# A change to a kernel

A Trainium2 kernel in raw Bass. Each change is traced through the code before it is run; then its result is given, and at the end why.

## The inputs

From the reference program:

~~~python
kernel_name = 'mk_prb_d1_jaxref_r4_9d6eb3'
_drawn_inputs = setup_inputs
def setup_inputs(seed: int=0):
    np.random.seed(seed)
    _w = jnp.asarray
    def _L0_attn_setup():
        import jax, jax.numpy as jnp
        import numpy as np
        N_HEAD = 16
        MA_K = 0.02
        LEAKY_SLOPE = 0.02
        NEG_INF = -1000000000.0
        def _heads(t, H):
            B, T, C = t.shape
            return t.reshape(B, T, H, C // H).transpose(0, 2, 1, 3)
        key = jax.random.key(seed)
        k1, k2, k3, k4 = jax.random.split(key, 4)
        B, T, C = (2, 512, 256)
        x = jax.random.normal(k1, (B, T, C), dtype=jnp.float32)
        s = 1.0 / np.sqrt(C)
        W_attn = jax.random.normal(k2, (C, 2 * C), dtype=jnp.float32) * s
        W_k2 = jax.random.normal(k3, (C, C), dtype=jnp.float32) * s
        W_proj = jax.random.normal(k4, (C, C), dtype=jnp.float32) * s
        return {'x': x, 'W_attn': W_attn, 'W_k2': W_k2, 'W_proj': W_proj}
    _L0_attn_in = _L0_attn_setup()
    def _L0_ffn_setup():
        import jax, jax.numpy as jnp
        import numpy as np
        DIM = 256
        def _reference_tuple_inner(x, W_r, W_k, W_v, mu_r, mu_k):
            B, T, C = x.shape
            x_prev = jnp.concatenate([jnp.zeros((B, 1, C), x.dtype), x[:, :-1, :]], axis=1)
            xr = mu_r * x + (1.0 - mu_r) * x_prev
            xk = mu_k * x + (1.0 - mu_k) * x_prev
            r = jax.nn.sigmoid(jnp.einsum('btc,dc->btd', xr, W_r))
            k = jnp.einsum('btc,dc->btd', xk, W_k)
            k_act = jnp.square(jax.nn.relu(k))
            out = r * jnp.einsum('btc,dc->btd', k_act, W_v)
            new_state = x[:, -1, :]
            return (out, new_state)
        key = jax.random.key(seed)
        ks = jax.random.split(key, 6)
        B, T, C = (8, 512, DIM)
        x = jax.random.normal(ks[0], (B, T, C), dtype=jnp.float32)
        s = 1.0 / np.sqrt(C)
        W_r = jax.random.uniform(ks[1], (C, C), jnp.float32, -s, s)
        W_k = jax.random.uniform(ks[2], (C, C), jnp.float32, -s, s)
        W_v = jax.random.uniform(ks[3], (C, C), jnp.float32, -s, s)
        mu_r = jax.random.uniform(ks[4], (C,), jnp.float32)
        mu_k = jax.random.uniform(ks[5], (C,), jnp.float32)
        return {'x': x, 'W_r': W_r, 'W_k': W_k, 'W_v': W_v, 'mu_r': mu_r, 'mu_k': mu_k}
    _L0_ffn_in = _L0_ffn_setup()
    _d = {'L0_attn_x': _L0_attn_in['x'], 'L0_attn_W_attn': _L0_attn_in['W_attn'], 'L0_attn_W_k2': _L0_attn_in['W_k2'], 'L0_attn_W_proj': _L0_attn_in['W_proj'], 'L0_ffn_W_r': _L0_ffn_in['W_r'], 'L0_ffn_W_k': _L0_ffn_in['W_k'], 'L0_ffn_W_v': _L0_ffn_in['W_v'], 'L0_ffn_mu_r': _L0_ffn_in['mu_r'], 'L0_ffn_mu_k': _L0_ffn_in['mu_k']}
    _x0 = _d['L0_attn_x']
    _d['L0_attn_x'] = jax.random.normal(jax.random.fold_in(jax.random.key(seed), 1), (4, 2048, 256), dtype=_x0.dtype)
    del _x0
    return _d
def setup_inputs(seed=0):
    import zlib
    import numpy as np
    out = dict(_drawn_inputs(seed))
    spreads = {}
    factors = {'L0_attn_W_k2': 64.0,
     'L0_ffn_W_r': 8.0,
     'L0_ffn_W_k': 8.0,
     'L0_ffn_W_v': 8.0,
     'L0_ffn_mu_r': 8.0,
     'L0_ffn_mu_k': 8.0,
     'L0_attn_W_attn': 8.0,
     'L0_attn_W_proj': 6.532}
    for name, (base, spread) in spreads.items():
        noise = np.random.default_rng([zlib.crc32(name.encode()), seed]).standard_normal(out[name].shape)
        drawn = base * np.exp(spread * noise) if base else spread * noise
        out[name] = jnp.asarray(drawn.astype(out[name].dtype))
    for name, factor in factors.items():
        out[name] = (out[name] * factor).astype(out[name].dtype)
    return out
~~~

## The kernel

This version passes the check below. Parts that the changes do not touch are left out, as marked.

~~~python
import concourse.bass as bass
from concourse import mybir
from contextlib import ExitStack
FP32 = mybir.dt.float32
BF16 = mybir.dt.bfloat16
ALU = mybir.AluOpType
ACT = mybir.ActivationFunctionType
AX = mybir.AxisListType
B, T, C = 4, 2048, 256
H = 16
D = C // H
P = 128
CB = C // P
CH = 512
# ... lines 15 to 17 left out
TPB = T // P
QH = 4
QPB = H // QH
NQ = B * QPB
# ... lines 22 to 30 left out
START = 16
# ... lines 32 to 45 left out
def project_stage(nc, ap, scr):
    with ExitStack() as ctx:
        def sb(name, shape, dt=FP32):
            return ctx.enter_context(nc.sbuf_tensor(name, shape, dt))
        def sem(name):
            return ctx.enter_context(nc.semaphore(name))
# ... lines 52 to 67 left out
        ident = sb("p_ident", [P, P])
# ... lines 69 to 82 left out
        bank = [ctx.enter_context(nc.psum_tensor(f"pbank{i}", [P, CH], FP32)) for i in range(8)]
# ... lines 84 to 131 left out
        with nc.Block() as block:
# ... lines 133 to 143 left out
            def _(pool):
                nc.gpsimd.memset(zrow[:, :], 0.0).then_inc(zeroed, 1)
                nc.gpsimd.memset(ident[:, :], 0.0).then_inc(consts, 1)
# ... lines 147 to 150 left out
                nc.gpsimd.affine_select(out=ident[:, :], in_=ident[:, :], compare_op=ALU.not_equal, fill=1.0,
# ... lines 152 to 174 left out
            def _(pe):
                pe.wait_ge(w_loaded, 16 * 7)
                pe.wait_ge(consts, 5)
                for i in range(3):
                    for k in range(CB):
                        for m in range(CB):
                            last = nc.tensor.transpose(bank[CB * i + k][:, P * m:P * (m + 1)],
                                                       w_ffn[i][:, m, P * k:P * (k + 1)], ident[:, :])
# ... lines 183 to 205 left out
        with nc.Block() as block:
            @block.vector
            def _(dve):
# ... lines 209 to 262 left out
                with dve.Fori(0, B - 1) as b:
# ... lines 264 to 266 left out
            def _(pe):
                def transpose_chunk(c, n):
                    pe.wait_ge(xn_done, START + n * TPC + TPC)
                    pe.wait_ge(relu_done, START + n * 2)
                    for k in range(CB):
                        for j in range(TPC):
                            last = nc.tensor.transpose(bank[k][:, P * j:P * (j + 1)],
                                                       xn[c % 2][:, j, P * k:P * (k + 1)], ident[:, :])
# ... lines 275 to 322 left out
                with pe.Fori(0, B - 1) as b:
# ... lines 324 to 326 left out
            def _(act):
# ... lines 328 to 363 left out
                with act.Fori(0, B - 1) as b:
# ... lines 365 to 367 left out
            def _(pool):
                with pool.Fori(0, B) as b:
                    for c in range(CPB):
                        n = b * CPB + c
                        pool.wait_ge(xn_done, START + n * TPC + TPC)
                        pool.wait_ge(v_stored[c % 2], START + (b * 2 + c // 2) * 16 * QPB)
# ... lines 374 to 391 left out
            def _(sp):
                def rows(dram, n):
                    return dram[at(n * CH, CH), :].rearrange("(j p) c -> p j c", p=P)
                with sp.Fori(0, B) as b:
                    for c in range(CPB):
# ... lines 397 to 401 left out
                        for qd in range(QPB):
                            sp.dma_start(scr.v[at(b * QPB + qd), ts, :].rearrange("a (j p) w -> p (a j) w", p=P),
# ... lines 404 to 408 left out
                        for m in range(4):
                            sp.wait_ge(low_done, START + n * 4 + m + 1)
                            dst = scr.q if m < 2 else scr.k
                            for half in range(2):
                                sp.dma_start(
                                    dst[at(b * QPB + 2 * (m % 2) + half), :, :, ts].rearrange("a s r t -> (a r) s t"),
# ... lines 415 to 419 left out
                for i in range(2):
                    sp.wait_ge(xn_stored[i], START + NC // 2 * 16)
                    sp.wait_ge(v_stored[i], START + NC // 2 * 16 * QPB)
# ... lines 423 to 426 left out
def attention_stage(nc, scr):
    NK = T // P
    BUFS = 3
# ... lines 430 to 451 left out
    with ExitStack() as ctx:
        def sb(name, shape, dt=FP32):
            return ctx.enter_context(nc.sbuf_tensor(name, shape, dt))
        def sem(name):
            return ctx.enter_context(nc.semaphore(name))
# ... lines 457 to 466 left out
        ident = sb("a_ident", [P, P], BF16)
# ... lines 468 to 489 left out
        with nc.Block() as block:
# ... lines 491 to 500 left out
            def _(pool):
                nc.gpsimd.memset(ident[:, :], 0.0).then_inc(consts, 1)
# ... lines 503 to 505 left out
                nc.gpsimd.affine_select(out=ident[:, :], in_=ident[:, :], compare_op=ALU.not_equal, fill=1.0,
# ... lines 507 to 511 left out
        def steps(eng, step):
            step(0, 0, True, False)
            with eng.Fori(0, (NQ - 1) // BUFS) as r:
                for s in range(1, BUFS + 1):
                    step(r, s, True, True)
            step(NQ // BUFS, NQ % BUFS, False, True)
        def filled(r, s):
            return r + s // BUFS + 1
        with nc.Block() as block:
            @block.sync
            def _(sp):
# ... lines 523 to 545 left out
                def step(r, s, more):
                    n = r * BUFS + s
                    sp.wait_ge(pv_done, START + (n - 1) * NB)
                    if more:
                        load(n + 1, (s + 1) % BUFS)
                    for c in range(CPB - 1):
                        store(n, c)
                    rows(n, s % BUFS)
                    store(n, CPB - 1)
# ... lines 555 to 557 left out
                with sp.Fori(0, (NQ - 1) // BUFS - 1) as r:
                    for s in range(1, BUFS + 1):
                        step(r, s, True)
                for s in range(1, BUFS + 1):
                    step((NQ - 1) // BUFS - 1, s, s < BUFS)
# ... lines 563 to 567 left out
            def _(pe):
                def peak(r, s, w):
# ... lines 570 to 577 left out
                    if diag:
                        last = nc.tensor.matmul(dst[:, wd - P:wd], ident[:, :], mask_qk[:, :], start=False, stop=True)
                    last.then_inc(peak_scored, 1)
                def turn(r, s):
# ... lines 582 to 586 left out
                    for i in range(NS):
                        last = nc.tensor.transpose(dst[0:NK * QH, P * i:P * (i + 1)], npart[:, i, :], ident[:, :])
                    last.then_inc(peak_scored, 1)
                def scores(r, s, b, half):
# ... lines 591 to 597 left out
                    for e in range(2):
# ... lines 599 to 601 left out
                        if diag:
                            last = nc.tensor.matmul(dst[:, e, 0:P], ident[:, :], mask_kq[:, :],
# ... lines 604 to 619 left out
                def step(r, s, peaks, main):
                    if peaks:
                        pe.wait_ge(q_loaded[s % BUFS], START + 16 * 2 * RQ * filled(r, s))
                    if not main:
                        for w in range(len(units)):
                            peak(r, s, w)
                        turn(r, s)
                        return
                    pe.wait_ge(m_loaded[(s - 1) % BUFS], START + 16 * NS * filled(r, s - 1))
                    pe.wait_ge(v_loaded[(s - 1) % BUFS], START + 16 * VQ * filled(r, s - 1))
                    done = 0
                    for b in range(NB):
                        todo = quota[b] - done if peaks else 0
                        gap = [todo // 3 + (todo % 3 > x) for x in range(3)]
                        for x in range(3):
                            if x < 2:
                                scores(r, s, b, x)
                            elif b > 0:
                                product(r, s, b - 1)
                            for _ in range(gap[x]):
                                peak(r, s, done)
                                done += 1
                        if peaks and b == turn_at:
                            turn(r, s)
                    product(r, s, NB - 1)
                pe.wait_ge(consts, BUFS + 7)
                steps(pe, step)
            @block.scalar
            def _(act):
                def step(r, s, peaks, main):
                    if not main:
                        return
                    m = r * BUFS + s - 1
                    for b, (c, j) in enumerate(blocks):
                        wd = CH - cut(c, j)
                        act.wait_ge(pv_done, START + m * NB + b - PAIRS + 1)
                        for half in range(2):
                            p = prob[(2 * (NB * (s - 1) + b) + half) % (2 * PAIRS)]
                            act.wait_ge(scored, START + m * 2 * NB + 2 * b + half + 1)
                            nc.scalar.activation(p[:, :, 0:wd], score[half][:, :, 0:wd], ACT.Exp,
                                                 scale=SCALE).then_inc(exp_done, 1)
                        if c and j == 0:
                            copy_sums(m, c - 1, b)
                    copy_sums(m, CPB - 1, NB)
# ... lines 664 to 667 left out
                steps(act, step)
            @block.vector
            def _(dve):
                def step(r, s, peaks, main):
                    if not peaks:
                        return
                    n = r * BUFS + s
                    for w, u in enumerate(units):
                        i, h, seg = u
                        dve.wait_ge(peak_scored, START + n * NU + w + 1)
                        if w == 0:
                            dve.wait_ge(nmax_done, START + n * 5)
                        nc.vector.tensor_reduce(pmax[:, NK * h + i, seg:seg + 1],
                                                slot[(NU * s + w) % SLOTS][:, 0:width(u)], AX.X,
                                                ALU.max).then_inc(peak_read, 1)
                    dve.wait_ge(peak_read, START + n * NU + NU - 1)
                    nc.vector.tensor_reduce(nmax[:, :], pmax[:, :, :], AX.X, ALU.max, negate=True
                                            ).then_inc(nmax_done, 1)
                    dve.wait_ge(nmax_done, START + n * 5 + 1)
                    nc.vector.tensor_copy(npart[:, 0, :], nmax[:, :]).then_inc(nmax_done, 1)
                    dve.wait_ge(nmax_done, START + n * 5 + 2)
                    nc.vector.tensor_tensor(nrest[:, :], nmax[:, :], npart[:, 0, :], ALU.subtract
                                            ).then_inc(nmax_done, 1)
                    dve.wait_ge(nmax_done, START + n * 5 + 3)
                    nc.vector.tensor_copy(npart[:, 1, :], nrest[:, :]).then_inc(nmax_done, 1)
                    dve.wait_ge(nmax_done, START + n * 5 + 4)
                    nc.vector.tensor_tensor(npart[:, 2, :], nrest[:, :], npart[:, 1, :], ALU.subtract
                                            ).then_inc(nmax_done, 1)
                    dve.wait_ge(peak_scored, START + n * NU + NU)
                    back = (s - 1) % BUFS
                    fills = r + (s - 1) // BUFS + 1
                    dve.wait_ge(m_loaded[back], START + 16 * NS * fills)
                    nc.vector.tensor_copy(mrow[:, :, :].rearrange("p s t -> p (s t)"),
                                          slot[(NU * s + NU - 1) % SLOTS][:, :].bitcast(BF16)[0:NK * QH, 0:NS * P]
                                          ).then_inc(peak_read, 1)
                dve.wait_ge(consts, BUFS + 7)
                steps(dve, step)
def mix_stage(nc, ap, scr):
    TILES = 2
    NI = TILES * B
    STEPS = TPB // TILES
    GH = P // D
    LOADS = 5 + GH
    with ExitStack() as ctx:
        def sb(name, shape, dt=FP32):
            return ctx.enter_context(nc.sbuf_tensor(name, shape, dt))
        def sem(name):
            return ctx.enter_context(nc.semaphore(name))
        w_proj = sb("w_proj", [P, CB, C])
        ident = sb("m_ident", [P, P])
        strict = sb("strict", [P, P])
        own = sb("own", [P, H])
        yraw = [sb(f"yraw{i}", [P, QPB, TILES * P]) for i in range(B)]
# ... lines 721 to 730 left out
        am = [sb(f"am{i}", [P, QPB, QH, P]) for i in range(2)]
        snew = [sb(f"snew{i}", [P, C]) for i in range(2)]
        y2t = [sb(f"y2t{i}", [P, QPB * P]) for i in range(2)]
# ... lines 734 to 737 left out
        abank = [ctx.enter_context(nc.psum_tensor(f"abank{i}", [P, QH, P], FP32)) for i in range(QPB)]
        ybank = ctx.enter_context(nc.psum_tensor("ybank", [P, CH], FP32))
        zbank = ctx.enter_context(nc.psum_tensor("zbank", [P, CH], FP32))
        obank = ctx.enter_context(nc.psum_tensor("obank", [P, QPB, P], FP32))
        kbank = ctx.enter_context(nc.psum_tensor("kbank", [P, CH], FP32))
        consts = sem("m_consts")
        zeroed = [sem(f"m_zeroed{i}") for i in range(B)]
        w_loaded = sem("m_w_loaded")
        loop_sems = []
        def loop_sem(name):
            loop_sems.append(sem(name))
            return loop_sems[-1]
        loaded = [loop_sem(f"m_loaded{i}") for i in range(B)]
        yt_done = loop_sem("m_yt")
        den_done = loop_sem("m_den")
        y_done = loop_sem("m_y")
        e_done = loop_sem("m_e")
        kt_done = loop_sem("m_kt")
        kat_done = loop_sem("m_kat")
        a_done = loop_sem("m_a")
        am_done = loop_sem("m_am")
        i_done = loop_sem("m_i")
        yi_done = loop_sem("m_yi")
        o_done = loop_sem("m_o")
        y2t_done = loop_sem("m_y2t")
        s_done = loop_sem("m_s")
        snew_done = loop_sem("m_snew")
        state_done = loop_sem("m_state")
        z_done = loop_sem("m_z")
        ysum_done = loop_sem("m_ysum")
        w_done = loop_sem("m_w")
        ysumt_done = loop_sem("m_ysumt")
        p_done = loop_sem("m_p")
        out_done = loop_sem("m_out")
        stored = [loop_sem(f"m_stored{i}") for i in range(2)]
        CONSTS = 5 + 4 + B
        with nc.Block() as block:
            @block.sync
            def _(sp):
                def load(r, b):
                    col = slice(r * TILES * P, (r + 1) * TILES * P) if isinstance(r, int) \
                        else bass.ds(r * (TILES * P), TILES * P)
                    row = r * (TILES * P) + b * T
                    def tokens(dram, first):
                        return dram[at(first, TILES * P), :].rearrange("(i p) c -> p i c", p=P)
                    sp.dma_start(yraw[b][:, :, :], scr.y[QPB * b:QPB * (b + 1), :, col].rearrange("q p t -> p q t")
                                 ).then_inc(loaded[b], 16)
                    sp.dma_start(ka[b][:, :, :], tokens(scr.ka, row)).then_inc(loaded[b], 16)
                    sp.dma_start(vnext[b][:, :, :], tokens(scr.xn, row + 1)).then_inc(loaded[b], 16)
                    sp.dma_start(qa[b][:, :, :], scr.qa[b, :, :, col].rearrange("k p t -> p k t")
                                 ).then_inc(loaded[b], 16)
                    for h in range(GH):
                        rows = slice(D * h, D * (h + 1))
                        sp.dma_start(qexp[b][rows, :, h, :], scr.qa[b, :, rows, col].rearrange("k p t -> p k t")
                                     ).then_inc(loaded[b], 16)
                    sp.dma_start(res[b][:, :, :], tokens(scr.res, row)).then_inc(loaded[b], 16)
                def store(r, k):
                    m = r * NI + k
                    row = (r * TILES + k // B) * P
                    sp.wait_ge(out_done, START + m + 1)
                    sp.dma_start(ap["out"][k % B, at(row, P), :], outt[k % 2][:, :]).then_inc(stored[k % 2], 16)
                for s in loop_sems:
                    sp.sem_inc(s, START)
                sp.dma_start(w_proj[:, :, :], ap["w_proj"].rearrange("(k p) n -> p k n", p=P)).then_inc(w_loaded, 16)
                for b in range(B):
                    sp.wait_ge(zeroed[b], 1)
                    load(0, b)
                with sp.Fori(0, STEPS - 1) as r:
                    for k in range(NI):
                        store(r, k)
                        if k >= NI - B:
                            load(r + 1, k % B)
                for k in range(NI):
                    store(STEPS - 1, k)
                for i in range(2):
                    sp.wait_ge(stored[i], START + STEPS * NI // 2 * 16)
            @block.tensor
            def _(pe):
                def span(k):
                    return slice(P * (k // B), P * (k // B + 1))
                def turn(r, k):
# ... lines 819 to 834 stand in the diff
                    for a in range(QPB):
                        pe.wait_ge(am_done, START + m * QPB - QPB + a + 1)
                        g, h0 = a * QH // GH, a * QH % GH
                        nc.tensor.matmul(abank[a][:, :, :], kat[k % 2][:, g, :],
                                         qexp[k % B][:, g, h0:h0 + QH, span(k)],
                                         start=True, stop=True).then_inc(a_done, 1)
                def carried(r, k):
                    m = r * NI + k
                    pe.wait_ge(state_done, START + m - B + 1)
                    pe.wait_ge(kat_done, START + m + 1)
                    pe.wait_ge(snew_done, START + m)
                    for g in range(CB):
                        last = nc.tensor.matmul(kbank[:, P * g:P * (g + 1)], qa[k % B][:, g, span(k)],
                                                state[k % B][:, P * g:P * (g + 1)], start=True, stop=True)
                    last.then_inc(i_done, 1)
                def apply(r, k):
                    m = r * NI + k
                    pe.wait_ge(y2t_done, START + m)
                    pe.wait_ge(e_done, START + m + 1)
                    pe.wait_ge(am_done, START + m * QPB + QPB)
                    for a in range(QPB):
                        for j in range(QH):
                            last = nc.tensor.matmul(obank[PAD * j:PAD * (j + 1), a, :], e[k % 2][:, QH * a + j, :],
                                                    am[k % 2][:, a, j, :], start=True, stop=True)
                    last.then_inc(o_done, 1)
                def turn_back(r, k):
                    m = r * NI + k
                    pe.wait_ge(y2t_done, START + m + 1)
                    pe.wait_ge(ysumt_done, START + m)
                    for q in range(QPB):
                        last = nc.tensor.transpose(zbank[:, P * q:P * (q + 1)], y2t[k % 2][:, P * q:P * (q + 1)],
                                                   ident[:, :])
                    last.then_inc(z_done, 1)
                def update(r, k, more):
                    m = r * NI + k
                    pe.wait_ge(yi_done, START + m + 1)
                    pe.wait_ge(kat_done, START + m + 1 + more)
                    for g in range(CB):
                        last = nc.tensor.matmul(kbank[:, C + P * g:C + P * (g + 1)],
# ... lines 874 to 880 stand in the diff
                        last = nc.tensor.transpose(
# ... lines 882 to 913 stand in the diff
                nc.gpsimd.memset(strict[:, :], 1.0).then_inc(consts, 1)
                nc.gpsimd.memset(own[:, :], 1.0).then_inc(consts, 1)
                for i in range(2):
                    nc.gpsimd.memset(e[i][:, :, :], 0.0).then_inc(consts, 1)
                pool.wait_ge(consts, 5)
                nc.gpsimd.affine_select(out=ident[:, :], in_=ident[:, :], compare_op=ALU.not_equal, fill=1.0,
                                        base=0, pattern=[[-1, P]], channel_multiplier=1).then_inc(consts, 1)
                nc.gpsimd.affine_select(out=strict[:, :], in_=strict[:, :], compare_op=ALU.is_gt, fill=0.0,
                                        base=0, pattern=[[1, P]], channel_multiplier=-1).then_inc(consts, 1)
                rows = own[:, :].rearrange("p (g h) -> p g h", g=CB)
                nc.gpsimd.affine_select(out=rows, in_=rows, compare_op=ALU.is_ge, fill=0.0,
                                        base=0, pattern=[[0, CB], [-D, GH]], channel_multiplier=1).then_inc(consts, 1)
                pool.wait_ge(consts, 8)
                nc.gpsimd.affine_select(out=rows, in_=rows, compare_op=ALU.is_ge, fill=0.0,
                                        base=D - 1, pattern=[[0, CB], [D, GH]],
                                        channel_multiplier=-1).then_inc(consts, 1)
                for b in range(B):
                    nc.gpsimd.memset(state[b][:, :], 0.0).then_inc(consts, 1)
                for b in (2, 3):
                    nc.gpsimd.memset(qexp[b][:, :, :, :], 0.0).then_inc(zeroed[b], 1)
                def error(r, k):
                    m = r * NI + k
                    pool.wait_ge(loaded[k % B], START + r * (16 * LOADS) + 16 * LOADS)
                    pool.wait_ge(y_done, START + m + 1)
                    pool.wait_ge(s_done, START + m - 1)
                    nc.gpsimd.tensor_tensor(e[k % 2][:, :, 0:D], y[k % 2][:, :, :],
                                            vnext[k % B][:, k // B, :].rearrange("p (h d) -> p h d", d=D),
                                            ALU.subtract).then_inc(e_done, 1)
                def keep(r, k):
                    m = r * NI + k
                    pool.wait_ge(i_done, START + m + 1)
                    pool.wait_ge(snew_done, START + m + 1)
                    nc.gpsimd.tensor_tensor(state[k % B][:, :], state[k % B][:, :], snew[k % 2][:, :],
                                            ALU.add).then_inc(state_done, 1)
                pool.wait_ge(consts, CONSTS)
                error(0, 0)
                with pool.Fori(0, STEPS - 1) as r:
                    for k in range(NI):
                        error(r + (k + 1) // NI, (k + 1) % NI)
                        keep(r, k)
                for k in range(NI):
                    if k < NI - 1:
                        error(STEPS - 1, k + 1)
                    keep(STEPS - 1, k)
            @block.scalar
            def _(act):
                def turned(r, k):
                    m = r * NI + k
                    act.wait_ge(kt_done, START + m + 1)
                    act.wait_ge(a_done, START + m * QPB - QPB)
                    nc.scalar.activation(kat[k % 2][:, :, :].rearrange("p g t -> p (g t)"), kbank[:, 0:C],
                                         ACT.Copy).then_inc(kat_done, 1)
                def back(r, k):
                    m = r * NI + k
                    act.wait_ge(o_done, START + m + 1)
                    act.wait_ge(z_done, START + m - 1)
                    nc.scalar.activation(y2t[k % 2][:, :], obank[:, :, :].rearrange("p q t -> p (q t)"),
                                         ACT.Copy).then_inc(y2t_done, 1)
                def both(r, k):
                    m = r * NI + k
                    act.wait_ge(w_done, START + m + 1)
# ... lines 975 to 990 stand in the diff
                    m = r * NI + k
                    dve.wait_ge(yt_done, START + m + 1)
                    sums = ybank[:, :].rearrange("p (h w) -> p h w", w=PAD)
                    nc.vector.reciprocal(den[k % 2][:, :], sums[:, :, D]).then_inc(den_done, 1)
                    dve.wait_ge(den_done, START + m + 1)
                    dve.wait_ge(yi_done, START + m - 1)
                    dve.wait_ge(e_done, START + m - 1)
                    nc.vector.tensor_tensor(y[k % 2][:, :, :], sums[:, :, 0:D],
                                            den[k % 2][:, :].unsqueeze(2).to_broadcast([P, H, D]),
                                            ALU.mult).then_inc(y_done, 1)
                def masks(r, k):
                    m = r * NI + k
                    dve.wait_ge(o_done, START + m - 1)
                    for a in range(QPB):
                        dve.wait_ge(a_done, START + m * QPB + a + 1)
                        nc.vector.tensor_tensor(am[k % 2][:, a, :, :], abank[a][:, :, :],
                                                strict[:, :].unsqueeze(1).to_broadcast([P, QH, P]),
                                                ALU.mult).then_inc(am_done, 1)
                def carried(r, k):
                    m = r * NI + k
                    dve.wait_ge(i_done, START + m + 1)
                    dve.wait_ge(y_done, START + m + 1)
                    dve.wait_ge(ysum_done, START + m - 1)
                    nc.vector.tensor_tensor(yi[k % 2][:, :, :], kbank[:, 0:C].rearrange("p (h d) -> p h d", d=D),
                                            y[k % 2][:, :, :], ALU.add).then_inc(yi_done, 1)
                def total(r, k):
                    m = r * NI + k
                    dve.wait_ge(z_done, START + m + 1)
                    dve.wait_ge(yi_done, START + m + 1)
                    dve.wait_ge(w_done, START + m - 1)
# ... lines 1021 to 1027 stand in the diff
                    nc.vector.tensor_tensor(snew[k % 2][:, :].rearrange("p (h d) -> p h d", d=D),
# ... lines 1029 to 1057 stand in the diff
    scr = Scratch(nc)
    project_stage(nc, ap, scr)
    attention_stage(nc, scr)
    mix_stage(nc, ap, scr)
_INS = ['L0_attn_x', 'L0_attn_W_attn', 'L0_attn_W_k2', 'L0_attn_W_proj', 'L0_ffn_W_r', 'L0_ffn_W_k',
        'L0_ffn_W_v', 'L0_ffn_mu_r', 'L0_ffn_mu_k']
_OUTS = [((B, T, C), 'float32')]
def kernel(**inputs):
    import numpy as _np
    import concourse.bacc as _bacc
    from concourse import mybir as _mybir
    from concourse.bass_utils import run_bass_kernel_spmd as _run
    nc = _bacc.Bacc("TRN2", target_bir_lowering=False, num_devices=1)
    arrays, args = {}, []
    for name in _INS:
        a = _np.ascontiguousarray(inputs[name])
        arrays[f"in_{name}_dram"] = a
        args.append(nc.dram_tensor(f"in_{name}_dram", a.shape, _mybir.dt.from_np(a.dtype), kind="ExternalInput").ap())
    for i, (shape, dtype) in enumerate(_OUTS):
        dt = _mybir.dt.from_np(_np.dtype(dtype))
        args.append(nc.dram_tensor(f"out_{i}_dram", shape, dt, kind="ExternalOutput").ap())
    build(nc, *args)
    r = _run(nc, [arrays], core_ids=[0])
    got = tuple(r.results[0][f"out_{i}_dram"] for i in range(len(_OUTS)))
    return got[0]
~~~

## The check

Each version is built for the chip and then run in the instruction-level simulator with its race detector on. The run must end, and the outputs must be finite and agree with the reference within bounds. A version can fail by a data race, a semaphore race, a deadlock, NaN or inf, wrong values, a read of memory that it has not written, or a refusal by the build. The simulator fills memory that was never written with NaN and refuses most reads of bytes that still belong to an earlier tile.

## Change 1, to the kernel above

~~~diff
--- before.py
+++ after.py
@@ -819,16 +819,16 @@
                     m = r * NI + k
                     b = k % B
                     pe.wait_ge(loaded[b], START + r * (16 * LOADS) + 16 * LOADS)
-                    pe.wait_ge(out_done, START + m - 1)
-                    for q in range(QPB):
-                        last = nc.tensor.transpose(ybank[:, P * q:P * (q + 1)], yraw[b][:, q, span(k)], ident[:, :])
-                    last.then_inc(yt_done, 1)
                     pe.wait_ge(yi_done, START + m)
                     pe.wait_ge(snew_done, START + m - 1)
                     for g in range(CB):
                         last = nc.tensor.transpose(kbank[:, P * g:P * (g + 1)], ka[b][:, k // B, P * g:P * (g + 1)],
                                                    ident[:, :])
                     last.then_inc(kt_done, 1)
+                    pe.wait_ge(out_done, START + m - 2)
+                    for q in range(QPB):
+                        last = nc.tensor.transpose(ybank[:, P * q:P * (q + 1)], yraw[b][:, q, span(k)], ident[:, :])
+                    last.then_inc(yt_done, 1)
                 def inner(r, k):
                     m = r * NI + k
                     pe.wait_ge(kat_done, START + m + 1)
@@ -874,7 +874,7 @@
                                                 ka[k % B][:, k // B, P * g:P * (g + 1)],
                                                 e[k % 2][:, GH * g:GH * (g + 1), 0:D], start=True, stop=True)
                     last.then_inc(s_done, 1)
-                def project(r, k, more):
+                def turn_sum(r, k):
                     m = r * NI + k
                     pe.wait_ge(ysum_done, START + m + 1)
                     for g in range(CB):
@@ -882,32 +882,43 @@
                             zbank[:, P * g:P * (g + 1)],
                             ysum[k % 2][:, GH * g:GH * (g + 1), :].rearrange("p h d -> p (h d)"), ident[:, :])
                     last.then_inc(w_done, 1)
+                def project(r, k, ahead):
+                    m = r * NI + k
                     pe.wait_ge(ysumt_done, START + m + 1)
-                    pe.wait_ge(y_done, START + m + 1 + more)
+                    pe.wait_ge(y_done, START + m + 1 + ahead)
+                    pe.wait_ge(out_done, START + m)
                     for g in range(CB):
                         last = nc.tensor.matmul(ybank[:, 0:C], ysumt[k % 2][:, g, :], w_proj[:, g, :],
                                                 start=(g == 0), stop=(g == CB - 1))
                     last.then_inc(p_done, 1)
-                def step(r, last):
+                def step(r, first, last):
                     for k in range(NI):
-                        more = not (last and k == NI - 1)
+                        after = not (last and k == NI - 1)
+                        before = not (first and k == 0)
                         r1, k1 = r + (k + 1) // NI, (k + 1) % NI
+                        r0, k0 = r + (k - 1) // NI, (k - 1) % NI
                         carried(r, k)
                         apply(r, k)
-                        if more:
+                        if after:
                             turn(r1, k1)
+                        if before:
+                            turn_sum(r0, k0)
+                        if after:
+                            inner(r1, k1)
                         turn_back(r, k)
-                        if more:
-                            inner(r1, k1)
-                        update(r, k, more)
-                        project(r, k, more)
+                        update(r, k, after)
+                        if before:
+                            project(r0, k0, 1 + after)
                 pe.wait_ge(consts, CONSTS)
                 pe.wait_ge(w_loaded, 16)
                 turn(0, 0)
                 inner(0, 0)
-                with pe.Fori(0, STEPS - 1) as r:
-                    step(r, False)
-                step(STEPS - 1, True)
+                step(0, True, False)
+                with pe.Fori(1, STEPS - 1) as r:
+                    step(r, False, False)
+                step(STEPS - 1, False, True)
+                turn_sum(STEPS - 1, NI - 1)
+                project(STEPS - 1, NI - 1, 0)
             @block.gpsimd
             def _(pool):
                 nc.gpsimd.memset(ident[:, :], 0.0).then_inc(consts, 1)
@@ -975,16 +986,19 @@
                     act.wait_ge(p_done, START + m - 1)
                     nc.scalar.activation(ysumt[k % 2][:, :, :].rearrange("p g t -> p (g t)"), zbank[:, 0:C],
                                          ACT.Copy).then_inc(ysumt_done, 1)
-                def step(r, last):
+                def step(r, first, last):
                     for k in range(NI):
-                        back(r, k)
                         if not (last and k == NI - 1):
                             turned(r + (k + 1) // NI, (k + 1) % NI)
-                        both(r, k)
+                        if not (first and k == 0):
+                            both(r + (k - 1) // NI, (k - 1) % NI)
+                        back(r, k)
                 turned(0, 0)
-                with act.Fori(0, STEPS - 1) as r:
-                    step(r, False)
-                step(STEPS - 1, True)
+                step(0, True, False)
+                with act.Fori(1, STEPS - 1) as r:
+                    step(r, False, False)
+                step(STEPS - 1, False, True)
+                both(STEPS - 1, NI - 1)
             @block.vector
             def _(dve):
                 def attention(r, k):
@@ -1021,7 +1035,7 @@
                     nc.vector.tensor_tensor(ysum[k % 2][:, :, :],
                                             zbank[:, :].rearrange("p (h w) -> p h w", w=PAD)[:, :, 0:D],
                                             yi[k % 2][:, :, :], ALU.add).then_inc(ysum_done, 1)
-                def finish(r, k):
+                def own_blocks(r, k):
                     m = r * NI + k
                     dve.wait_ge(s_done, START + m + 1)
                     dve.wait_ge(state_done, START + m - 1)
@@ -1029,29 +1043,33 @@
                                             kbank[:, C:2 * C].rearrange("p (h d) -> p h d", d=D),
                                             own[:, :].unsqueeze(2).to_broadcast([P, H, D]),
                                             ALU.mult).then_inc(snew_done, 1)
+                def finish(r, k):
+                    m = r * NI + k
                     dve.wait_ge(p_done, START + m + 1)
                     dve.wait_ge(stored[k % 2], START + (r * (NI // 2) + k // 2) * 16)
                     nc.vector.tensor_tensor(outt[k % 2][:, :], ybank[:, 0:C], res[k % B][:, k // B, :],
                                             ALU.add).then_inc(out_done, 1)
-                def step(r, last):
+                def step(r, first, last):
                     for k in range(NI):
-                        more = not (last and k == NI - 1)
                         r1, k1 = r + (k + 1) // NI, (k + 1) % NI
                         carried(r, k)
-                        if more:
+                        if not (last and k == NI - 1):
                             attention(r1, k1)
+                            masks(r1, k1)
+                        own_blocks(r, k)
                         total(r, k)
-                        if more:
-                            masks(r1, k1)
-                        finish(r, k)
+                        if not (first and k == 0):
+                            finish(r + (k - 1) // NI, (k - 1) % NI)
                 for b in (0, 1):
                     nc.vector.memset(qexp[b][:, :, :, :], 0.0).then_inc(zeroed[b], 1)
                 dve.wait_ge(consts, CONSTS)
                 attention(0, 0)
                 masks(0, 0)
-                with dve.Fori(0, STEPS - 1) as r:
-                    step(r, False)
-                step(STEPS - 1, True)
+                step(0, True, False)
+                with dve.Fori(1, STEPS - 1) as r:
+                    step(r, False, False)
+                step(STEPS - 1, False, True)
+                finish(STEPS - 1, NI - 1)
 def build(nc, x, w_attn, w_k2, w_proj, w_r, w_k, w_v, mu_r, mu_k, out):
     ap = dict(x=x, w_attn=w_attn, w_k2=w_k2, w_proj=w_proj, w_r=w_r, w_k=w_k, w_v=w_v,
               mu_r=mu_r, mu_k=mu_k, out=out)
~~~

### Trace

1. Hunks in diff order.
 - PE `turn`: the kbank transposes (kt_done) now come before the ybank transposes (yt_done). The ybank wait changes from `out_done START + m - 1` to `START + m - 2`.
 - PE `project` is split into `turn_sum` (zbank, ysum, w_done) and `project` (ybank, ysumt, p_done). `project` gains `out_done START + m`, and `more` becomes `ahead`.
 - PE `step`: `turn_sum` and `project` run one tile late. Round 0 is peeled, and a tail is added.
 - ACT `step`: `turned(m+1)`, `both(m-1)`, `back(m)`, with a tail `both`.
 - DVE: `finish` is split into `own_blocks` (kbank upper half, snew) and `finish` (ybank, res, outt). The order is carried(m), attention(m+1), masks(m+1), own_blocks(m), total(m), finish(m-1), with a tail `finish`.

2. Indices. T=2048 and P=128 give TPB=16, so STEPS=8, NI=8 and m runs 0..63. Round 0 is step(0), rounds 1..6 are the loop, and round 7 is the last. At k=0, `r + (k - 1) // NI, (k - 1) % NI` gives (r-1, 7), so m is 8(r-1)+7 = 8r-1. At r=0, k=0 the late calls are skipped by `before`. Delayed tiles 0..62 run in the steps and 63 in the tail, so each runs once. Pool and SP still cover 0..63.

3. ybank, middle tile m=10. Is `out_done - 2` too weak? `turn(11)` waits for out_done START+9, so finish(8) has read the bank. PE is in step 10, and its last project was project(8) in step 9, whose reader is finish(8). The transposes are thus behind the last reader.
 In the same step `project(9, ahead=2)` waits for `y_done START + 12`, so attention(11) has finished. Its reciprocal came earlier, behind `den_done`. It also waits for `out_done START + 9`. Next, turn(12) waits for out_done START+10, which is finish(9). The alternation transpose 11, read 11, project 9, read 9, transpose 12 is ordered at every link.
 The two accumulating matmuls of `project` are adjacent, with start on g=0, so no other `start` in the bank splits the group.

4. zbank. `turn_sum(9)` waits for `ysum_done START + 10`, so total(9) has read. `turn_back(10)` waits for `ysumt_done START + m` = START+10, so both(9) has read the lower half. total(10) waits for z_done START+11. turn_sum(10) in step 11 waits for ysum_done START+11. Can ACT and DVE read the bank together? total(10) follows turn_back(10), which follows both(9), so they cannot. This matters because the Trainium skill's PSUM page says that even two reads on one bank and quadrant collide.

5. kbank. `turn(11)` waits for yi_done START+11 (DVE carried(10) has read the lower half) and snew_done START+10 (own_blocks(9) has read the upper half). `update(10, True)` waits for `kat_done START + m + 1 + more` = START+12, so turned(11) has left the bank. PE carried(11) waits for kat_done START+12 and snew_done START+11, so own_blocks(10) is out. Moving own_blocks ahead of total does not weaken any of these waits. For tile 63 there is no turned(64), and `after` is False, so the wait is for START+64, which is reachable.

6. abank and obank. inner(11) rewrites abank[a] after am_done START+40+a+1, which is masks(10). masks(11) waits for a_done START+44+a+1. apply(11) waits for y2t_done START+11, so back(10) has read obank.

7. Two-deep SBUF buffers, for tile 11 against tile 9 or the equivalent pair.
 - kat: turned(11) waits for a_done START+40, which is inner(9).
 - am: masks(11) waits for o_done START+10, which is apply(9).
 - y: attention(11) waits for yi_done and e_done START+10, so both readers of y(9) are done.
 - den: carried(10) already waited for y_done START+11.
 - e: error(11) waits for s_done START+10. update(9) is later on PE than apply(9), and the skill's TensorE page says matmuls complete in program order.
 - yi: carried(11) waits for ysum_done START+10, which is total(9).
 - ysum is now read later. total(11) waits for w_done START+10, which is turn_sum(9), run in PE step 10.
 - ysumt: both(11) waits for p_done START+10, which is project(9), run in step 10.
 - y2t: back(11) waits for z_done START+10.
 - snew: own_blocks(11) waits for state_done START+10.
 - outt: finish(11), r=1 and k=3, waits for stored[1] at START+(4+1)*16. Odd tiles 1,3,5,7,9 make exactly five stores.

8. Reloads. Does SP overwrite inputs that the delayed work still needs? `load(r + 1, b)` follows `store(r, 4+b)`, thus out_done for tile 8r+4+b. finish of that tile has read res, and it followed p_done, which PE issued after the tile's turn, inner, carried and update. error of that tile was joined by PE through e_done. Every reader is covered, and earlier tile 8r+b is older still. The waits on loaded[b] for round r are also all passed before its next increments.

9. Does the delay starve the loads? turn(8(r+1)+b) runs in PE step 8r+7+b. Its load needs finish(8r+4+b), which runs in step 8r+5+b. Two steps of slack remain. With b=0 and r=0: turn(8) in step 7, finish(4) in step 5.

10. Cycle search in middle step m.
 - PE carried needs turned(m) and own_blocks(m-1), both from step m-1.
 - apply needs back(m-1), masks(m) and error(m). error(m) needs attention(m) and update(m-2).
 - - turn(m+1) needs DVE carried(m), which needs only i_done from another engine, and finish(m-2), which closed step m-1.
 - turn_sum(m-1) needs total(m-1) from step m-1.
 - inner(m+1) needs ACT turned(m+1), which is first in ACT's step. DVE sits in attention(m+1) then masks(m+1), and both feeds precede turn_back on PE.
 - turn_back(m) needs back(m), behind both(m-1), which needs w_done from the turn_sum already issued.
 - update(m) has no new need. project(m-1) needs attention(m+1), which needs no later PE work.
 - DVE own_blocks, total and finish(m-1) then meet s_done, z_done and p_done in turn.
 - Pool error(m+1) needs y_done START+m+2 and s_done START+m, and keep(m) follows own_blocks(m). No cycle appears.

11. First trips. turn(0,0) waits for out_done START-2 = 14, which SP's `sem_inc(s, START)` supplies. Step 0: turn(1) waits START-1, turn_back(0) waits for ysumt_done START, and neither needs skipped work. Step 1: project(0,2) waits for y_done START+3, attention(2), and out_done START.

12. Last trips. Step 63: turn_sum(62), turn_back(63), update(63), then project(62, 1) waits for y_done START+64, the final value, and out_done START+62. DVE runs finish(62). The PE tail waits for ysum_done START+64, then ysumt_done START+64, y_done START+64 and out_done START+63. ACT's tail both(63) needs w_done START+64 and p_done START+62. DVE's tail needs p_done START+64 and stored[1] at START+31*16, all produced. SP's final counts of 32 stores per parity are met.

13. Legality and values. No operand, buffer or engine is new, only order and waits. The data read for each tile keeps its parity and batch index, with `res[k % B][:, k // B, :]` using the shifted k. The arithmetic of each tile is unchanged.

14. Weighing. No fault was found. The riskiest new access is project(m-1) writing ybank after turn(m+1) has filled it. It is closed by `pe.wait_ge(y_done, START + m + 1 + ahead)`, and the return path is closed by `out_done START + m - 2` in `turn`. Some risk remains in the left-out lines and in how loop-register waits with a shifted round lower. The forecast is a pass.

Verdict before the run: it passes the check (chance of passing: 91 in 100).

### Result

The version passed the check.

## Why change 1 passed

A near version failed with a data race:

~~~text
PsumBankConflict: PSUM bank conflict (core 0): PE WRITE(ybank) and the earlier DVE READ(ybank) both use PSUM bank 4, partitions 0-31, and nothing orders them: the earlier instruction is DVE instruction #3755 and engine PE is only synchronized with DVE instructions through #3754.
Prior Instruction I-15792 : DVE TensorTensor wait:S[m_stored0]>=512 out=[dt.float32@outt0_set:[[256, 128], [1, 256]]] in=[dt.float32@ybank_set:[[512, 128], [1, 256]], dt.float32@mres2_set+256:[[512, 128], [1, 256]]] op=AluOpType.add  update:S[m_out]++1
[cut]
~~~

From that version to this one:

~~~diff
--- before.py
+++ after.py
@@ -887,4 +887,5 @@
                     pe.wait_ge(ysumt_done, START + m + 1)
                     pe.wait_ge(y_done, START + m + 1 + ahead)
+                    pe.wait_ge(out_done, START + m)
                     for g in range(CB):
                         last = nc.tensor.matmul(ybank[:, 0:C], ysumt[k % 2][:, g, :], w_proj[:, g, :],
~~~

The riskiest place is the PE tail. Inside the steps, `turn(m+1)` waits on out_done before refilling ybank. After tile 63 there is no further `turn`, and `project(STEPS - 1, NI - 1, 0)` writes ybank with nothing from that route behind it.

DVE ends step 63 with own_blocks(63), total(63), finish(62). The tail's `turn_sum` waits for `ysum_done START + 64`, which total(63) gives, and ysumt_done follows from it. `y_done START + 64` is older. None of these covers finish(62), which reads ybank.

The near version's message names that reader: `S[m_stored0]>=512` is 16 + 31*16, and mres2 is tile 62's `res`. PE is "only synchronized with DVE instructions through #3754", likely total(63), and the read is #3755. The message prints no PE id, but the PE write is the tail's project(63): finish(62) itself waits for the p_done of project(62), and project(63) is the only PE write of ybank after that.

The added `pe.wait_ge(out_done, START + m)`, with m=63, waits for 63 increments, hence finish(62). The deciding rule, that two engines on one PSUM bank and quadrant must be ordered, comes from the message and from the Trainium skill's PSUM page. That page measures real collisions on trn2, so without the wait a chip could raise `PSUM_COLLISION` and read wrong data (not run).

The trace in hindsight. The forecast was right. Step 3 decided the middle trips by following the ybank links through out_done and y_done, and step 12 lists the deciding wait for the tail, "out_done START+63". Step 12 only tests that this value is reached. It does not say that the wait alone orders finish(62) before project(63). Step 14 names the middle-trip write under `y_done` as riskiest, whereas the near run failed on finish(62), so the tail was the weaker place. The pass settles for the simulator the doubt of step 14 about the left-out lines and the shifted loop-register waits. It settles nothing about the chip.

To carry over. When a software-pipelined stage is delayed by one tile and gets a tail call, recheck each reused PSUM bank in that tail: an order that came from the next tile's fill is absent there, so some wait that covers the last reader, here the one on its own semaphore, must supply it.
